# A change to a kernel

A Trainium2 kernel in Tile. Each change is traced through the code before it is run; then its result is given, and at the end why.

## The kernel

This version passes the check below.

~~~python
from contextlib import ExitStack
import concourse.bass as bass
import concourse.tile as tile
from concourse import mybir, bass_isa
from concourse.bass import ds
from concourse.ap import dram_disjoint_views
from concourse.masks import make_identity, make_upper_triangular
from concourse._compat import with_exitstack
F32 = mybir.dt.float32
BF16 = mybir.dt.bfloat16
I32 = mybir.dt.int32
U32 = mybir.dt.uint32
I16 = mybir.dt.int16
AF = mybir.ActivationFunctionType
ALU = mybir.AluOpType
AX = mybir.AxisListType
P = 128
QMAX = 127.0
MAGIC = 12582912.0
LN_EPS = 1e-5
@with_exitstack
def adaln_ffn_kernel(
    ctx: ExitStack,
    tc: tile.TileContext,
    xT: bass.AP,
    langs: bass.AP,
    small: bass.AP,
    w_gate: bass.AP,
    w_up: bass.AP,
    w_down: bass.AP,
    w_gate_T: bass.AP,
    w_up_T: bass.AP,
    w_down_T: bass.AP,
    W1: bass.AP,
    b1: bass.AP,
    W2: bass.AP,
    b2: bass.AP,
    gamma: bass.AP,
    beta: bass.AP,
    Wr: bass.AP,
    Wx: bass.AP,
    out: bass.AP,
):
    nc = tc.nc
    B, _, KC, S = xT.shape
    T = B * S
    NL1, D, A = W1.shape
    E = Wr.shape[1]
    I = w_gate_T.shape[1] // KC
    LR = (small.shape[1] - 2 * D - 2) // KC
    R = 16
    NL0 = LR // R
    NJ = S // P
    NT = T // P
    NM = (I + P - 1) // P
    rows = [min(P, I - m * P) for m in range(NM)]
    assert D == KC * P and S == 512 and LR <= P and rows[-1] % 32 == 0 and A % 32 == 0 and A < P
    const = ctx.enter_context(tc.tile_pool(name="const", bufs=1))
    dram = ctx.enter_context(tc.tile_pool(name="dram", bufs=1, space=bass.MemoryType.DRAM))
    psum = None
    def bank(name):
        return psum.tile([P, 512], F32, tag="ps", name=name)
    ident = const.tile([P, P], F32, name="ident")
    make_identity(nc, ident)
    pcol = const.tile([P, 1], F32, name="pcol")
    nc.gpsimd.iota(pcol, pattern=[[0, 1]], base=0, channel_multiplier=1, allow_small_or_imprecise_dtypes=True)
    def act_scale(top, sig, name):
        scale = const.tile([P, 1], F32, name=f"{name}_scale")
        nc.vector.tensor_scalar(scale, sig, top, 1.0 / QMAX, ALU.mult, ALU.mult)
        inv = const.tile([P, 1], F32, name=f"{name}_inv")
        nc.vector.reciprocal(inv, scale)
        return scale, inv
    ROW = D + 4
    CAP = T + P
    lists = dram.tile([E * CAP + P, ROW], F32, name="lists")
    own_rows = dram_disjoint_views(lists, 2 * NT)
    rt = ctx.enter_context(tc.tile_pool(name="rt", bufs=1))
    pad = rt.tile([P, ROW], F32, name="pad")
    nc.vector.memset(pad, 0.0)
    nc.gpsimd.iota(pad[:, D : D + 1].bitcast(I32), pattern=[[0, 1]], base=T, channel_multiplier=1)
    upper = rt.tile([P, P], BF16, name="upper")
    make_upper_triangular(nc, upper, diag=False)
    ones = rt.tile([P, P], BF16, name="ones")
    nc.vector.memset(ones, 1.0)
    iot = rt.tile([P, NJ, E], F32, name="iot")
    nc.gpsimd.iota(iot, pattern=[[0, NJ], [1, E]], base=0, channel_multiplier=0, allow_small_or_imprecise_dtypes=True)
    start = rt.tile([P, NJ, E], F32, name="start")
    nc.gpsimd.iota(
        start, pattern=[[0, NJ], [CAP, E]], base=0, channel_multiplier=0, allow_small_or_imprecise_dtypes=True
    )
    half = rt.tile([P, NJ], F32, name="half")
    nc.vector.memset(half, -0.5)
    sofar = rt.tile([P, E], BF16, name="sofar")
    nc.vector.memset(sofar, 0.0)
    full = NM - 1
    last = rows[-1]
    assert 2 * last == P and KC == 2
    with tc.tile_pool(name="l0", bufs=1) as l0, tc.tile_pool(name="vp", bufs=2) as vp, tc.tile_pool(
        name="adw", bufs=2
    ) as adw:
        wgT = l0.tile([P, KC, I], BF16, name="wgT")
        wuT = l0.tile([P, KC, I], BF16, name="wuT")
        wdT = l0.tile([P, NM, D], BF16, name="wdT")
        swg = l0.tile([P, NM], F32, name="swg")
        swu = l0.tile([P, NM], F32, name="swu")
        swd = l0.tile([P, KC], F32, name="swd")
        x_sb = l0.tile([P, B, KC, S], F32, name="x_sb")
        yq = l0.tile([P, B, KC, S], BF16, name="yq")
        HB = B // 2
        PAIR = (2 * full + 1) * S
        lower = l0.tile([P, HB // 2 * PAIR], F32, name="lower")
        upper_ = l0.tile([P, HB // 2 * PAIR], F32, name="upper_")
        NY = 2 * KC * S
        spots = [lower[:, HB // 2 * PAIR - (3 - k) * NY :][:, :NY] for k in range(3)]
        spots.append(upper_[:, HB // 2 * PAIR - NY :])
        y_pairs = [sp.rearrange("p (z c t) -> p z c t", z=2, c=KC) for sp in spots]
        hmax = l0.tile([P, HB, NM], F32, name="hmax")
        def h_pair(k):
            return (lower if k < HB // 2 else upper_)[:, k % 2 * PAIR : (k % 2 + 1) * PAIR]
        def h_full(k):
            return h_pair(k)[:, : 2 * full * S].rearrange("p (m z t) -> p m z t", z=2, t=S)
        def h_last(k):
            return h_pair(k)[:, 2 * full * S :]
        def rounded(dst, src, inv):
            v = vp.tile([P, 3 * S], I16, tag="v", name="v")
            shape = list(src.shape)[1:]
            n = shape[0] if len(shape) == 1 else shape[0] * shape[1]
            v = v[:, :n] if len(shape) == 1 else v[:, :n].rearrange("p (a b) -> p a b", b=shape[1])
            nc.scalar.activation(v, src, AF.Copy, scale=inv)
            return lambda: nc.vector.tensor_scalar(dst, v, QMAX, -QMAX - 1.0, ALU.min, ALU.max)
        batches = [dict() for _ in range(B)]
        langs_sb = l0.tile([P, HB + 2 * B], I32, name="langs_sb")
        wr = l0.tile([P, KC, E], F32, name="wr")
        def fetch_adapter(b):
            st = batches[b]
            l = nc.sync.value_load(langs_sb[0:1, HB + B + b : HB + B + b + 1], min_val=0, max_val=NL1 - 1)
            st["w1"] = w1 = adw.tile([P, KC, A], F32, name="w1")
            nc.sync.dma_start(w1, W1[ds(l, 1)].rearrange("o (c p) a -> p (o c) a", p=P))
            st["w2"] = w2 = adw.tile([A + 1, D], F32, name="w2")
            nc.sync.dma_start(w2[:A], W2[ds(l, 1)].rearrange("o a h -> (o a) h"))
            nc.sync.dma_start(w2[A : A + 1], b2[ds(l, 1)])
            st["b1c"] = b1c = adw.tile([A, 1], F32, name="b1c")
            nc.sync.dma_start(b1c, b1[ds(l, 1)].rearrange("o a -> a o"))
            st["gam"] = gam = adw.tile([P, D], F32, name="gam")
            nc.sync.dma_start(gam, gamma[ds(l, 1)].rearrange("o d -> (o d)").partition_broadcast(P))
            st["bet"] = bet = adw.tile([P, D], F32, name="bet")
            nc.sync.dma_start(bet, beta[ds(l, 1)].rearrange("o d -> (o d)").partition_broadcast(P))
        with tc.tile_pool(name="hw", bufs=1) as hw, tc.tile_pool(
            name="wide", bufs=4, space=bass.MemoryType.PSUM
        ) as wide, tc.manual_schedule():
            def banks(name):
                return wide.tile([P, 2 * S], F32, tag="pw", name=name)
            HR = P // 2
            assert LR == HR
            nc.scalar.dma_start(langs_sb, langs)
            small_sb = hw.tile([P, KC * LR + D + 2 + D], F32, name="small_sb")
            nc.sync.dma_start(small_sb, small)
            aT = small_sb[:, : KC * LR].rearrange("p (c r) -> p c r", r=LR)
            bT = small_sb[:, KC * LR :][:, :D]
            clips = small_sb[:, KC * LR + D :][:, :2]
            emb_sb = small_sb[:NL0, KC * LR + D + 2 :]
            taken = 0
            def piece(w, a, b):
                nonlocal taken
                raw = upper_[:, taken : taken + a * b]
                taken += a * b
                nc.sync.dma_start(raw, w)
                return raw.rearrange("p (a b) -> p a b", b=b)
            for b in range(4):
                nc.sync.dma_start(x_sb[:, b], xT[b])
            raw_g = piece(w_gate, NM, D)
            for b in range(4, B):
                nc.sync.dma_start(x_sb[:, b], xT[b])
            raw_u = piece(w_up, NM, D)
            raw_gT = piece(w_gate_T, KC, I)
            raw_uT = piece(w_up_T, KC, I)
            raw_d = piece(w_down, KC, I)
            raw_dT = piece(w_down_T, NM, D)
            assert taken <= HB // 2 * PAIR - NY
            nc.sync.dma_start(wr, Wr.rearrange("(c p) e -> p c e", p=P))
            nc.sync.dma_start(lists[E * CAP :], pad)
            sig = hw.tile([P, 2], F32, name="sig")
            nc.scalar.activation(sig, clips, AF.Sigmoid)
            warm = hw.tile([P, 2], F32, name="warm")
            nc.scalar.activation(warm, sig, AF.Silu)
            idf = hw.tile([P, HB + B], F32, name="idf")
            nc.vector.tensor_copy(idf, langs_sb[:, : HB + B])
            prow = hw.tile([P, 1], F32, name="prow")
            nc.vector.tensor_copy(prow[:HR], pcol[:HR])
            nc.vector.tensor_scalar(prow[HR:], pcol[HR:], float(HR), None, ALU.subtract)
            off = hw.tile([P, HB], F32, name="off")
            nc.vector.tensor_scalar(off, idf[:, :HB], float(R), prow, ALU.mult, ALU.subtract)
            low = hw.tile([P, HB], F32, name="low")
            nc.vector.tensor_scalar(low, off, 0.0, None, ALU.is_le)
            mask = hw.tile([P, HB], F32, name="mask")
            nc.vector.scalar_tensor_tensor(mask, off, -float(R), low, ALU.is_gt, ALU.mult)
            hot = hw.tile([NL0, B], F32, name="hot")
            nc.vector.tensor_scalar(hot, idf[:NL0, HB:], pcol[:NL0], None, ALU.is_equal)
            emb = hw.tile([P, KC, B], F32, name="emb")
            pe = banks("pe")
            for c in range(KC):
                nc.tensor.matmul(
                    pe[:, c * B : (c + 1) * B], lhsT=emb_sb[:, c * P : (c + 1) * P], rhs=hot, start=True, stop=True
                )
            nc.vector.tensor_copy(emb.rearrange("p c b -> p (c b)"), pe[:, : KC * B])
            ymax = hw.tile([P, HB], F32, name="ymax")
            def abs_max(dst, src):
                nc.vector.tensor_reduce(dst, src, AX.X, ALU.max, apply_absolute_value=True)
            def lora_in(k):
                pr = banks("pr")
                for c in range(KC):
                    for z in range(2):
                        nc.tensor.matmul(
                            pr[z * HR : (z + 1) * HR, :S],
                            lhsT=aT[:, c],
                            rhs=x_sb[:, 2 * k + z, c],
                            start=c == 0,
                            stop=c == KC - 1,
                        )
                t = hw.tile([P, S], F32, tag="t", bufs=2, name="t")
                nc.scalar.activation(t, pr[:, :S], AF.Copy, scale=mask[:, k : k + 1])
                return t
            def lora_out(k, t):
                for c in range(KC):
                    py = banks("py")
                    for z in range(2):
                        zs = slice(z * HR, (z + 1) * HR)
                        nc.tensor.matmul(
                            py[:, z * S : (z + 1) * S], lhsT=bT[zs, c * P : (c + 1) * P], rhs=t[zs], start=True, stop=True
                        )
                    for z in range(2):
                        b = 2 * k + z
                        nc.scalar.activation(
                            y_pairs[k][:, z, c], py[:, z * S : (z + 1) * S], AF.Identity, bias=emb[:, c, b : b + 1]
                        )
            def row_scales(name, raw, scale):
                top = hw.tile(list(scale.shape), F32, name=f"top_{name}")
                abs_max(top, raw)
                nc.vector.tensor_scalar(scale, top, 1.0 / QMAX, None, ALU.mult)
                inv = hw.tile(list(scale.shape), F32, name=f"inv_{name}")
                nc.vector.reciprocal(inv, scale)
                return inv
            def across(pi, at, col, n):
                nc.tensor.transpose(pi[:, at : at + n], col.to_broadcast([n, P]), ident[:n, :n])
            def spread(inv):
                pi = banks("pi")
                for m in range(NM):
                    across(pi, m * P, inv[: rows[m], m : m + 1], rows[m])
                return pi
            def weight_in(name, raw_T, pi):
                wq = hw.tile([P, KC, I], I16, tag="wq", bufs=2, name=f"wq_{name}")
                nc.vector.tensor_tensor(wq, raw_T, pi[:, :I].unsqueeze(1).to_broadcast([P, KC, I]), ALU.mult)
                return wq.rearrange("p c i -> p (c i)")
            def abs_max_all(dst, stats, name):
                own = hw.tile([P, 1], F32, name=name)
                nc.vector.tensor_reduce(own, stats, AX.X, ALU.max)
                pi = banks("pi")
                across(pi, 0, own, P)
                nc.vector.tensor_reduce(dst, pi[:, :P], AX.X, ALU.max)
            ts = {0: lora_in(0)}
            for k in range(HB):
                if k + 1 < HB:
                    ts[k + 1] = lora_in(k + 1)
                if k == 0:
                    inv_g = row_scales("g", raw_g, swg)
                elif k == 3:
                    inv_u = row_scales("u", raw_u, swu)
                    pi_g = spread(inv_g)
                    wq_g = weight_in("g", raw_gT, pi_g)
                lora_out(k, ts.pop(k))
                abs_max(ymax[:, k : k + 1], y_pairs[k].rearrange("p z c t -> p (z c t)"))
            nc.scalar.copy(wgT.rearrange("p c i -> p (c i)"), wq_g)
            ytop = hw.tile([P, 1], F32, name="ytop")
            abs_max_all(ytop, ymax, "ytop_own")
            pi_u = spread(inv_u)
            sx, rx = act_scale(ytop, sig[:, 0:1], "x")
            def round_y(b):
                return rounded(
                    yq[:, b].rearrange("p c t -> p (c t)"), y_pairs[b // 2][:, b % 2].rearrange("p c t -> p (c t)"), rx
                )
            for w_scale in (swg, swu):
                nc.vector.tensor_scalar(w_scale, w_scale, sx, None, ALU.mult)
            first = round_y(0)
            second = round_y(1)
            wq_u = weight_in("u", raw_uT, pi_u)
            first()
            nc.vector.tensor_copy(wuT.rearrange("p c i -> p (c i)"), wq_u)
            second()
            def gate_chunk(k, m, by_pool):
                ms = slice(m * P, (m + 1) * P)
                h = h_full(k)[:, m].rearrange("p z t -> p (z t)")
                pg, pu = banks("pg"), banks("pu")
                for p, w in ((pg, wgT), (pu, wuT)):
                    for c in range(KC):
                        for z in range(2):
                            nc.tensor.matmul(
                                p[:, z * S : (z + 1) * S],
                                lhsT=w[:, c, ms],
                                rhs=yq[:, 2 * k + z, c],
                                start=c == 0,
                                stop=c == KC - 1,
                            )
                finish(h, pg, pu, m, by_pool)
            def finish(h, pg, pu, m, by_pool):
                n = h.shape[1]
                g = hw.tile([P, 2 * S], F32, bufs=3, tag="g", name="g")[:, :n]
                nc.scalar.activation(g, pg[:, :n], AF.Silu, scale=swg[:, m : m + 1])
                if by_pool:
                    u = hw.tile([P, 2 * S], F32, bufs=2, tag="u", name="u")
                    nc.scalar.activation(u, pu[:, :n], AF.Copy, scale=swu[:, m : m + 1])
                    nc.gpsimd.tensor_tensor(h, u, g, ALU.mult)
                else:
                    nc.vector.scalar_tensor_tensor(h, pu[:, :n], swu[:, m : m + 1], g, ALU.mult, ALU.mult)
            def last_chunk(k):
                pg, pu = banks("pg"), banks("pu")
                for p, w in ((pg, wgT), (pu, wuT)):
                    for c in range(KC):
                        for z in range(2):
                            nc.tensor.matmul(
                                p[z * last : (z + 1) * last, :S],
                                lhsT=w[:, c, full * P :],
                                rhs=yq[:, 2 * k + z, c],
                                start=c == 0,
                                stop=c == KC - 1,
                            )
                finish(h_last(k), pg, pu, full, False)
            def chunk_max(k, m):
                src = h_last(k) if m == full else h_full(k)[:, m].rearrange("p z t -> p (z t)")
                abs_max(hmax[:, k, m : m + 1], src)
            for k in range(HB):
                later = [b for b in (2 * k + 2, 2 * k + 3) if b < B]
                gate_chunk(k, 0, True)
                gate_chunk(k, 1, False)
                gate_chunk(k, 2, True)
                seconds = [round_y(b) for b in later]
                chunk_max(k, 0)
                chunk_max(k, 1)
                for second in seconds:
                    second()
                gate_chunk(k, 4, True)
                gate_chunk(k, 3, False)
                chunk_max(k, 2)
                last_chunk(k)
                chunk_max(k, 3)
                chunk_max(k, full)
                chunk_max(k, 4)
                if k == 0:
                    inv_d = row_scales("d", raw_d, swd)
                    fetch_adapter(0)
                    fetch_adapter(1)
                elif k == 1:
                    pi = banks("pi")
                    for c in range(KC):
                        across(pi, c * P, inv_d[:, c : c + 1], P)
                    wq_d = hw.tile([P, NM, D], I16, tag="wqd", name="wq_d")
                    nc.vector.tensor_tensor(wq_d, raw_dT, pi[:, :D].unsqueeze(1).to_broadcast([P, NM, D]), ALU.mult)
                    nc.vector.tensor_copy(wdT.rearrange("p m h -> p (m h)"), wq_d.rearrange("p m h -> p (m h)"))
            htop = l0.tile([P, 1], F32, name="htop")
            abs_max_all(htop, hmax.rearrange("p b k -> p (b k)"), "htop_own")
            sh, rh = act_scale(htop, sig[:, 1:2], "h")
            nc.vector.tensor_scalar(swd, swd, sh, None, ALU.mult)
        psum = ctx.enter_context(tc.tile_pool(name="psum", bufs=8, space=bass.MemoryType.PSUM))
        with tc.tile_pool(name="ad", bufs=2) as ad:
            ha_sb = [ad.tile([A + 1, S], F32, bufs=1, name=f"ha{k}") for k in range(2)]
            for ha in ha_sb:
                nc.gpsimd.memset(ha[A : A + 1], 1.0)
            flat = yq.rearrange("p b c t -> p (b c t)")
            hq_sb = [
                flat[:, k * full * S : (k + 1) * full * S].rearrange("p (m t) -> p m t", t=S) for k in range(2)
            ]
            hl_sb = [flat[:, (2 * full + k) * S : (2 * full + k + 1) * S] for k in range(2)]
            def quantise(b):
                batches[b]["hq"] = hq = hq_sb[b % 2]
                batches[b]["x"] = x_sb[:, b]
                h = h_full(b // 2)[:, :, b % 2]
                for m0, m1 in ((0, 1), (1, 3), (3, 5)) if b == 0 else ((0, 3), (3, 5)):
                    rounded(hq[:, m0:m1], h[:, m0:m1], rh)()
                if b % 2 == 0:
                    rounded(hl_sb[b // 2 % 2], h_last(b // 2), rh)()
            def down_and_add(b):
                hq, xb = batches[b].pop("hq"), batches[b]["x"]
                zs = slice(b % 2 * last, (b % 2 + 1) * last)
                for c in range(KC):
                    pd = bank("pd")
                    cs = slice(c * P, (c + 1) * P)
                    for m in range(full):
                        nc.tensor.matmul(pd, lhsT=wdT[:, m, cs], rhs=hq[:, m], start=m == 0, stop=False)
                    nc.tensor.matmul(pd, lhsT=wdT[zs, full, cs], rhs=hl_sb[b // 2 % 2][zs], start=False, stop=True)
                    nc.vector.scalar_tensor_tensor(xb[:, c], pd, swd[:, c : c + 1], xb[:, c], ALU.mult, ALU.add)
            def adapter_in(b):
                st = batches[b]
                ph = bank("ph")
                for c in range(KC):
                    nc.tensor.matmul(
                        ph[:A], lhsT=st["w1"][:, c], rhs=st["x"][:, c], start=c == 0, stop=c == KC - 1
                    )
                st["ha"] = ha = ha_sb[b % 2]
                nc.scalar.activation(ha[:A], ph[:A], AF.Relu, bias=st["b1c"])
            def turn_x(b):
                batches[b]["xtok"] = xtok = ad.tile([P, NJ, D], F32, name="xtok")
                for j in range(0, NJ, 2):
                    pt = bank("pt2")
                    for k in range(2):
                        for c in range(KC):
                            nc.tensor.transpose(
                                pt[:, k * D + c * P : k * D + (c + 1) * P],
                                batches[b]["x"][:, c, (j + k) * P : (j + k + 1) * P],
                                ident,
                            )
                    nc.scalar.copy(xtok[:, j : j + 2].rearrange("p t d -> p (t d)"), pt)
                nc.sync.dma_start(out[b * S : (b + 1) * S].rearrange("(j p) d -> p j d", p=P), xtok)
            def adapter_out_and_moments(b):
                st = batches[b]
                st["row"] = row = ad.tile([P, NJ, ROW], F32, bufs=3, name="row")
                mv = ad.tile([P, NJ, 2], F32, name="mv")
                for j in range(0, NJ, 2):
                    pz = bank("pz")
                    for k in range(2):
                        nc.tensor.matmul(
                            pz[:, k * D : (k + 1) * D],
                            lhsT=st["ha"][:, (j + k) * P : (j + k + 1) * P],
                            rhs=st["w2"],
                            start=True,
                            stop=True,
                        )
                    nc.vector.tensor_tensor(
                        row[:, j : j + 2, :D], pz.rearrange("p (k d) -> p k d", d=D), st["xtok"][:, j : j + 2], ALU.add
                    )
                    for k in range(2):
                        sq = ad.tile([P, 6], F32, bufs=4, name="sq")
                        nc.vector.bn_stats(sq, row[:, j + k, :D])
                        nc.vector.bn_aggr(mv[:, j + k], sq)
                va = ad.tile([P, NJ], F32, name="va")
                nc.vector.tensor_scalar(va, mv[:, :, 1], LN_EPS, None, ALU.add)
                r0 = ad.tile([P, NJ], F32, name="r0")
                nc.gpsimd.tensor_tensor(r0, va, half, ALU.pow)
                for j in range(NJ):
                    z = row[:, j, :D]
                    nc.vector.scalar_tensor_tensor(z, z, mv[:, j, 0:1], st["gam"], ALU.subtract, ALU.mult)
                st["va"], st["r0"] = va, r0
            def norm(b):
                st = batches[b]
                row, va, r0 = st["row"], st["va"], st["r0"]
                q = ad.tile([P, NJ], F32, name="q")
                nc.vector.tensor_tensor(q, r0, r0, ALU.mult)
                nc.vector.tensor_tensor(q, q, va, ALU.mult)
                nc.vector.tensor_scalar(q, q, -0.5, 1.5, ALU.mult, ALU.add)
                rstd = ad.tile([P, NJ], F32, name="rstd")
                nc.vector.tensor_tensor(rstd, r0, q, ALU.mult)
                for j in range(NJ):
                    z = row[:, j, :D]
                    nc.vector.scalar_tensor_tensor(z, z, rstd[:, j : j + 1], st["bet"], ALU.mult, ALU.add)
            def turn_z(b):
                st = batches[b]
                st["zT"] = zT = ad.tile([P, KC, S], F32, name="zT")
                for c in range(KC):
                    pt = bank("pt3")
                    for j in range(NJ):
                        nc.tensor.transpose(
                            pt[:, j * P : (j + 1) * P], st["row"][:, j, c * P : (c + 1) * P], ident
                        )
                    nc.scalar.copy(zT[:, c], pt)
            def choose(b):
                st = batches[b]
                pl = bank("pl")
                for j in range(NJ):
                    for c in range(KC):
                        nc.tensor.matmul(
                            pl[:, j * E : (j + 1) * E],
                            lhsT=st["zT"][:, c, j * P : (j + 1) * P],
                            rhs=wr[:, c],
                            start=c == 0,
                            stop=c == KC - 1,
                        )
                lg = ad.tile([P, NJ, E], F32, name="lg")
                nc.vector.tensor_copy(lg.rearrange("p t e -> p (t e)"), pl[:, : NJ * E])
                top = ad.tile([P, NJ, 8], F32, name="top")
                idx = ad.tile([P, NJ, 8], U32, name="idx")
                for j in range(NJ):
                    nc.vector.max(top[:, j], lg[:, j])
                    nc.vector.max_index(idx[:, j], top[:, j], lg[:, j])
                idxf = ad.tile([P, NJ, 2], F32, name="idxf")
                nc.vector.tensor_copy(idxf, idx[:, :, 0:2])
                st["hot"] = hot = [ad.tile([P, NJ, E], F32, name=f"hot{k}") for k in range(2)]
                for k in range(2):
                    nc.vector.tensor_tensor(
                        hot[k], iot, idxf[:, :, k : k + 1].to_broadcast([P, NJ, E]), ALU.is_equal
                    )
                st["both"] = both = ad.tile([P, NJ, E], BF16, name="both")
                nc.vector.tensor_tensor(both, hot[0], hot[1], ALU.add)
                gap = ad.tile([P, NJ], F32, name="gap")
                nc.vector.tensor_tensor(gap, top[:, :, 0], top[:, :, 1], ALU.subtract)
                th = ad.tile([P, NJ], F32, name="th")
                nc.scalar.activation(th, gap, AF.Tanh, scale=0.5)
                row = st["row"]
                nc.gpsimd.iota(
                    row[:, :, D : D + 1].bitcast(I32), pattern=[[P, NJ]], base=b * S, channel_multiplier=1
                )
                nc.vector.tensor_scalar(row[:, :, D + 1], th, 0.5, 0.5, ALU.mult, ALU.add)
                nc.vector.tensor_scalar(row[:, :, D + 2], th, -0.5, 0.5, ALU.mult, ALU.add)
                nc.vector.tensor_copy(row[:, :, D + 3], idxf[:, :, 0])
            def hand_out(b):
                st = batches[b]
                both, hot = st["both"], st["hot"]
                pr = bank("prank")
                rank = pr[:, : NJ * E]
                nc.tensor.matmul(rank, lhsT=upper, rhs=both.rearrange("p t e -> p (t e)"), start=True, stop=False)
                for j in range(NJ):
                    rj = pr[:, j * E : (j + 1) * E]
                    for i in range(j):
                        nc.tensor.matmul(rj, lhsT=ones, rhs=both[:, i], start=False, stop=False)
                    nc.tensor.matmul(rj, lhsT=ones, rhs=sofar, start=False, stop=j == NJ - 1)
                grown = ad.tile([P, E], BF16, name="grown")
                with nc.allow_low_precision(reason="counts of at most 32"):
                    nc.vector.tensor_reduce(grown, both.rearrange("p t e -> p e t"), AX.X, ALU.add)
                    nc.vector.tensor_tensor(sofar, sofar, grown, ALU.add)
                place = ad.tile([P, NJ, E], F32, name="place")
                nc.vector.tensor_tensor(
                    place.rearrange("p t e -> p (t e)"), rank, start.rearrange("p t e -> p (t e)"), ALU.add
                )
                slot = ad.tile([P, NJ, 2], F32, name="slot")
                for k in range(2):
                    nc.vector.tensor_tensor(hot[k], hot[k], place, ALU.mult)
                    nc.vector.tensor_reduce(slot[:, :, k], hot[k], AX.X, ALU.add)
                sloti = ad.tile([P, NJ, 2], I32, bufs=3, name="sloti")
                nc.vector.tensor_copy(sloti, slot)
                for j in range(NJ):
                    for k in range(2):
                        nc.gpsimd.indirect_dma_start(
                            out=own_rows[(b * NJ + j) * 2 + k],
                            out_offset=bass.IndirectOffsetOnAxis(ap=sloti[:, j, k : k + 1], axis=0),
                            in_=st["row"][:, j],
                            in_offset=None,
                        )
            with tc.manual_schedule(engines={mybir.EngineType.SP, mybir.EngineType.PE}):
                quantise(0)
                for i in range(B + 3):
                    if 1 <= i <= B:
                        adapter_in(i - 1)
                    if 3 <= i:
                        hand_out(i - 3)
                    if 1 <= i <= B:
                        turn_x(i - 1)
                    if i + 1 < B:
                        quantise(i + 1)
                    if i < B:
                        down_and_add(i)
                    if 2 <= i < B + 2:
                        turn_z(i - 2)
                    if 1 <= i <= B:
                        adapter_out_and_moments(i - 1)
                    if 1 <= i and i + 1 < B:
                        fetch_adapter(i + 1)
                    if 2 <= i < B + 2:
                        choose(i - 2)
                    if 1 <= i <= B:
                        norm(i - 1)
    NBLK = 2 * T // P + E - 1
    pn = bank("pn")
    nc.tensor.matmul(pn[:E, 0:1], lhsT=sofar, rhs=ones[:, 0:1], start=True, stop=True)
    nc.tensor.matmul(pn[0:1, E : 2 * E], lhsT=ones[:, 0:1], rhs=sofar, start=True, stop=True)
    ends = rt.tile([1, E], F32, name="ends")
    nc.vector.tensor_tensor(ends, pn[0:1, E : 2 * E], start[0:1, 0], ALU.add)
    endi = rt.tile([1, E], I32, name="endi")
    nc.vector.tensor_copy(endi, ends)
    for e in range(E):
        r = nc.sync.value_load(endi[0:1, e : e + 1], min_val=e * CAP, max_val=e * CAP + T)
        nc.sync.dma_start(lists[ds(r, P)], pad)
    nb = rt.tile([E, 1], F32, name="nb")
    nc.vector.tensor_scalar(nb, pn[:E, 0:1], 1.0 / P, (P - 1) / (2.0 * P), ALU.mult, ALU.add)
    nc.vector.tensor_scalar(nb, nb, MAGIC, -MAGIC, ALU.add, ALU.add)
    tri = rt.tile([E, E], F32, name="tri")
    make_upper_triangular(nc, tri)
    onesf = rt.tile([E, P], F32, name="onesf")
    nc.vector.memset(onesf, 1.0)
    pc = bank("pc")
    nc.tensor.matmul(pc[:E, 0:1], lhsT=tri, rhs=nb, start=True, stop=True)
    cum = rt.tile([E, 1], F32, name="cum")
    nc.vector.tensor_copy(cum, pc[:E, 0:1])
    NW = 3
    RUN = NBLK // NW
    assert NBLK == NW * RUN
    number = rt.tile([P, NBLK], F32, name="number")
    nc.gpsimd.iota(
        number.rearrange("p (k s) -> p k s", s=NW),
        pattern=[[1, RUN], [RUN, NW]],
        base=0,
        channel_multiplier=0,
        allow_small_or_imprecise_dtypes=True,
    )
    after = rt.tile([E, NBLK], F32, name="after")
    nc.vector.tensor_scalar(after, number[:E], cum, None, ALU.is_ge)
    before_ = rt.tile([E, NBLK], F32, name="before_")
    nc.vector.tensor_scalar(before_, after, nb, None, ALU.mult)
    pe_ = bank("pe_")
    nc.tensor.matmul(pe_[:, :NBLK], lhsT=onesf, rhs=after, start=True, stop=True)
    nc.tensor.matmul(pe_[0:1, P : P + NBLK], lhsT=onesf[:, 0:1], rhs=before_, start=True, stop=True)
    expert = rt.tile([P, NBLK], F32, name="expert")
    nc.vector.tensor_copy(expert, pe_[:, :NBLK])
    first = rt.tile([1, NBLK], F32, name="first")
    nc.vector.tensor_tensor(first, number[0:1], pe_[0:1, P : P + NBLK], ALU.subtract)
    nc.vector.tensor_scalar(first, first, float(P), None, ALU.mult)
    nc.vector.scalar_tensor_tensor(first, expert[0:1], float(CAP), first, ALU.mult, ALU.add)
    nc.vector.tensor_scalar(first, first, float(E * CAP), None, ALU.min)
    wexp = rt.tile([1, NBLK], F32, name="wexp")
    nc.vector.tensor_scalar(wexp, expert[0:1], float(E - 1), None, ALU.min)
    fresh = rt.tile([1, NBLK], F32, name="fresh")
    nc.vector.memset(fresh, 1.0)
    nc.vector.tensor_tensor(fresh[:, NW:], wexp[:, NW:], wexp[:, :-NW], ALU.not_equal)
    steer = rt.tile([1, NBLK, 3], I32, name="steer")
    nc.vector.tensor_copy(steer[:, :, 0], first)
    nc.vector.tensor_scalar(steer[:, :, 1], wexp, float(P), None, ALU.mult)
    nc.vector.tensor_copy(steer[:, :, 2], fresh)
    GU = 2 * I
    AHEAD = 4
    NH = 3
    wsb = ctx.enter_context(tc.tile_pool(name="wsb", bufs=1))
    gu_sb = [wsb.tile([P, KC, GU], F32, name=f"gu{s}") for s in range(NW)]
    dn_sb = [wsb.tile([P, NM, D], F32, name=f"dn{s}") for s in range(NW)]
    hid_sb = [wsb.tile([P, NM, P], F32, name=f"hid{s}") for s in range(NH)]
    for hid in hid_sb:
        nc.gpsimd.memset(hid[:last, full], 0.0)
    mo = ctx.enter_context(tc.tile_pool(name="mo", bufs=3))
    steps = {}
    def fetch_rows(i):
        r = nc.sync.value_load(steer[0:1, i, 0:1], min_val=0, max_val=E * CAP)
        xb = mo.tile([P, ROW], F32, bufs=AHEAD + 4, name="xb")
        nc.sync.dma_start(xb, lists[ds(r, P)])
        steps[i] = dict(xb=xb)
    def fetch_gate_up(i):
        st = steps[i]
        st["w"] = nc.sync.value_load(steer[0:1, i, 1:2], min_val=0, max_val=(E - 1) * P)
        st["f"] = nc.sync.value_load(steer[0:1, i, 2:3], min_val=0, max_val=1)
        st["gu"] = gu_sb[i % NW]
        nc.sync.dma_start(
            st["gu"].rearrange("p c n -> p (c n)"),
            Wx[ds(st["w"], P), : KC * GU],
            cond=st["f"] > 0,
            bounds_check="skip_entire_dma",
        )
    def fetch_down(i):
        st = steps[i]
        st["dn"] = dn_sb[i % NW]
        nc.sync.dma_start(
            st["dn"].rearrange("p m d -> p (m d)"),
            Wx[ds(st["w"], P), KC * GU :],
            cond=st["f"] > 0,
            bounds_check="skip_entire_dma",
        )
    def turn(i):
        st = steps[i]
        xb = st["xb"]
        pt = bank("pt4")
        for c in range(KC):
            nc.tensor.transpose(pt[:, c * P : (c + 1) * P], xb[:, c * P : (c + 1) * P], ident)
        xbT = mo.tile([P, KC, P], F32, name="xbT")
        nc.scalar.copy(xbT.rearrange("p c t -> p (c t)"), pt[:, :D])
        st["xbT"] = xbT
        m0 = mo.tile([P, 1], F32, name="m0")
        nc.vector.tensor_scalar(m0, xb[:, D + 3 : D + 4], expert[:, i : i + 1], None, ALU.is_equal)
        dw = mo.tile([P, 1], F32, name="dw")
        nc.vector.tensor_tensor(dw, xb[:, D + 1 : D + 2], xb[:, D + 2 : D + 3], ALU.subtract)
        wt = mo.tile([P, 1], F32, name="wt")
        nc.vector.scalar_tensor_tensor(wt, dw, m0, xb[:, D + 2 : D + 3], ALU.mult, ALU.add)
        st["wt"] = wt
    def gate_up(i):
        st = steps[i]
        gu, xbT = st["gu"], st["xbT"]
        pa, pb, pd = bank("pga"), bank("pgb"), bank("pgc")
        spots = [(pa, m * P) for m in range(4)] + [(pb, m * P) for m in range(4)] + [(pd, 0), (pd, P), (pd, 2 * P)]
        hid = hid_sb[i % NH]
        g = mo.tile([P, NM, P], F32, name="g")
        for n, (bk, at) in enumerate(spots):
            for c in range(KC):
                nc.tensor.matmul(
                    bk[:, at : at + P], lhsT=gu[:, c, n * P : (n + 1) * P], rhs=xbT[:, c], start=c == 0, stop=c == KC - 1
                )
        nc.scalar.activation(g[:, :4].rearrange("p m t -> p (m t)"), pa, AF.Silu)
        nc.vector.tensor_tensor(
            hid[:, :4].rearrange("p m t -> p (m t)"), pb, g[:, :4].rearrange("p m t -> p (m t)"), ALU.mult
        )
        nc.scalar.activation(g[:, 4], pd[:, :P], AF.Silu)
        nc.vector.tensor_tensor(hid[:, 4], pd[:, P : 2 * P], g[:, 4], ALU.mult)
        nc.scalar.activation(g[last : 2 * last, 5], pd[:last, 2 * P : 3 * P], AF.Silu)
        nc.vector.tensor_tensor(
            hid[last : 2 * last, 5], pd[last : 2 * last, 2 * P : 3 * P], g[last : 2 * last, 5], ALU.mult
        )
        st["hid"] = hid
    def down(i):
        st = steps.pop(i)
        hid, dn = st["hid"], st["dn"]
        po = bank("po")
        for m in range(NM):
            nc.tensor.matmul(po[:, :D], lhsT=hid[:, m], rhs=dn[:, m], start=m == 0, stop=m == NM - 1)
        y = mo.tile([P, D], F32, name="y")
        nc.vector.tensor_scalar(y, po[:, :D], st["wt"], None, ALU.mult)
        nc.gpsimd.indirect_dma_start(
            out=out,
            out_offset=bass.IndirectOffsetOnAxis(ap=st["xb"][:, D : D + 1].bitcast(I32), axis=0),
            in_=y,
            in_offset=None,
            compute_op=ALU.add,
        )
    assert full == 5 and last * 2 == P
    with tc.manual_schedule(engines={mybir.EngineType.SP, mybir.EngineType.PE}):
        fetch_rows(0)
        for i in range(NW):
            if i > 0:
                fetch_rows(i)
            fetch_gate_up(i)
            if i < NW - 1:
                fetch_down(i)
        for i in range(NW, AHEAD):
            fetch_rows(i)
        turn(0)
        for i in range(NBLK):
            gate_up(i)
            if i + AHEAD < NBLK:
                fetch_rows(i + AHEAD)
            if i + NW < NBLK:
                fetch_gate_up(i + NW)
            if i + 1 < NBLK:
                turn(i + 1)
            if i > 0:
                down(i - 1)
            if i + NW - 1 < NBLK:
                fetch_down(i + NW - 1)
        down(NBLK - 1)
_INS = ["L1_cond_W1", "L1_cond_b1", "L1_cond_W2", "L1_cond_b2", "L1_cond_gamma", "L1_cond_beta", "L1_ffn_Wr"]
def kernel(**inputs):
    import numpy as _np
    import concourse.bacc as _bacc
    import concourse.tile as _tile
    from concourse import mybir as _mybir
    from concourse.bass_utils import run_bass_kernel_spmd as _run
    nc = _bacc.Bacc("TRN2", target_bir_lowering=False, num_devices=1)
    arrays, args = {}, {}
    def give(name, a):
        a = _np.ascontiguousarray(a)
        arrays[f"in_{name}_dram"] = a
        args[name] = nc.dram_tensor(f"in_{name}_dram", a.shape, _mybir.dt.from_np(a.dtype), kind="ExternalInput").ap()
    for name in _INS:
        give(name, inputs[name])
    B, S, D = inputs["x"].shape
    give("x", _np.asarray(inputs["x"]).reshape(B, S, D // 128, 128).transpose(0, 3, 2, 1))
    l0, l1 = (_np.asarray(inputs[f"itok_B_0_{n}"]).astype(_np.int32) for n in (3, 8))
    pairs = _np.repeat(l0.reshape(-1, 2).T, 64, axis=0)
    give("languages", _np.concatenate([pairs, _np.tile(_np.concatenate([l0, l1]), (128, 1))], axis=1))
    LR = inputs["L0_cond_lora_A"].shape[0] * inputs["L0_cond_lora_A"].shape[1]
    a = _np.asarray(inputs["L0_cond_lora_A"]).reshape(LR, D // 128, 128).transpose(2, 1, 0).reshape(128, -1)
    b = _np.tile(_np.asarray(inputs["L0_cond_lora_B"]).transpose(0, 2, 1).reshape(LR, D), (128 // LR, 1))
    clips = _np.tile(_np.concatenate([inputs["L0_ffn_clip_x"], inputs["L0_ffn_clip_down"]]), (128, 1))
    emb = _np.asarray(inputs["L0_cond_lang_embed"])
    give("L0_small", _np.concatenate([a, b, clips, _np.tile(emb, (128 // emb.shape[0], 1))], axis=1))
    def chunks(w):
        w = _np.asarray(w)
        if w.shape[0] % 128:
            w = _np.concatenate([w, w[-64:]])
        return w.reshape(-1, 128, w.shape[1]).transpose(1, 0, 2).reshape(128, -1)
    for name in ("w_gate", "w_up", "w_down"):
        w = _np.asarray(inputs[f"L0_ffn_{name}"])
        give(f"L0_ffn_{name}", chunks(w))
        give(f"L0_ffn_{name}_T", chunks(w.T))
    Wg, Wu, Wd = (_np.asarray(inputs[f"L1_ffn_{n}"]) for n in ("Wg", "Wu", "Wd"))
    E, D, I = Wg.shape
    gu = [Wg[..., :512], Wu[..., :512], Wg[..., 512:640], Wu[..., 512:640], Wg[..., 640:], Wu[..., 640:]]
    gu = _np.concatenate(gu, axis=2).reshape(E, D // 128, 128, 2 * I).transpose(0, 2, 1, 3).reshape(E, 128, -1)
    dn = _np.concatenate([Wd[:, :640], Wd[:, 640:], Wd[:, 640:]], axis=1)
    dn = dn.reshape(E, 6, 128, D).transpose(0, 2, 1, 3).reshape(E, 128, -1)
    give("L1_ffn_W", _np.concatenate([gu, dn], axis=2).reshape(E * 128, -1))
    out = nc.dram_tensor("out_0_dram", (B * S + 128, D), _mybir.dt.float32, kind="ExternalOutput").ap()
    order = ["x", "languages", "L0_small"]
    order += [f"L0_ffn_{n}" for n in ("w_gate", "w_up", "w_down", "w_gate_T", "w_up_T", "w_down_T")]
    order += [f"L1_cond_{n}" for n in ("W1", "b1", "W2", "b2", "gamma", "beta")] + ["L1_ffn_Wr", "L1_ffn_W"]
    with _tile.TileContext(nc) as tc:
        adaln_ffn_kernel(tc, *(args[name] for name in order), out)
    r = _run(nc, [arrays], core_ids=[0])
    return r.results[0]["out_0_dram"][: B * S].reshape(B, S, D)
~~~

## The check

Each version is built for the chip and then run in the instruction-level simulator with its race detector on. The run must end, and the outputs must be finite and agree with the reference within bounds. A version can fail by a data race, a semaphore race, a deadlock, NaN or inf, wrong values, a read of memory that it has not written, or a refusal by the build. The simulator fills memory that was never written with NaN and refuses most reads of bytes that still belong to an earlier tile. Tile gives a tile its slot at its first write; tiles of one tag take their slots in the order in which the code first writes them, while other ready work may be reordered; a deadlock over slots is found when the kernel is built. The race detector takes semaphore waits and drains, with what follows from them, as order. Queue order serves between TensorE's matmuls and transposes, except in the row-tile case below; on another engine it does not order a compute instruction's write after an earlier compute instruction's read, whatever the distance. It also counts as data races, when nothing orders them, two engines on one PSUM bank and 32-partition quadrant, reads included; two matmuls from different row tiles of one tiling mode into one bank and quadrant; and two Pool instructions in which different Q7 cores both read or both write the same 16 partitions, the cores being counted from each operand's start partition. A wait on an engine's compute instruction covers its earlier compute instructions. Most reads of SBUF or PSUM bytes last written under another tensor's name are refused, padding included.

## Change 1, to the kernel above

~~~diff
--- before.py
+++ after.py
@@ -578,13 +578,20 @@
     cum = rt.tile([E, 1], F32, name="cum")
     nc.vector.tensor_copy(cum, pc[:E, 0:1])
     NW = 3
-    RUN = NBLK // NW
-    assert NBLK == NW * RUN
+    SURE = 2 * T // P
+    RUN = SURE // NW
     number = rt.tile([P, NBLK], F32, name="number")
     nc.gpsimd.iota(
-        number.rearrange("p (k s) -> p k s", s=NW),
+        number[:, : NW * RUN].rearrange("p (k s) -> p k s", s=NW),
         pattern=[[1, RUN], [RUN, NW]],
         base=0,
+        channel_multiplier=0,
+        allow_small_or_imprecise_dtypes=True,
+    )
+    nc.gpsimd.iota(
+        number[:, NW * RUN :],
+        pattern=[[1, NBLK - NW * RUN]],
+        base=NW * RUN,
         channel_multiplier=0,
         allow_small_or_imprecise_dtypes=True,
     )
@@ -607,6 +614,9 @@
     fresh = rt.tile([1, NBLK], F32, name="fresh")
     nc.vector.memset(fresh, 1.0)
     nc.vector.tensor_tensor(fresh[:, NW:], wexp[:, NW:], wexp[:, :-NW], ALU.not_equal)
+    used = rt.tile([1, 1], I32, name="used")
+    nc.tensor.matmul(pc[0:1, 8:9], lhsT=nb, rhs=onesf[:, 0:1], start=True, stop=True)
+    nc.vector.tensor_copy(used, pc[0:1, 8:9])
     steer = rt.tile([1, NBLK, 3], I32, name="steer")
     nc.vector.tensor_copy(steer[:, :, 0], first)
     nc.vector.tensor_scalar(steer[:, :, 1], wexp, float(P), None, ALU.mult)
@@ -713,19 +723,40 @@
         for i in range(NW, AHEAD):
             fetch_rows(i)
         turn(0)
-        for i in range(NBLK):
+        for i in range(SURE):
             gate_up(i)
             if i + AHEAD < NBLK:
                 fetch_rows(i + AHEAD)
-            if i + NW < NBLK:
-                fetch_gate_up(i + NW)
-            if i + 1 < NBLK:
-                turn(i + 1)
+            fetch_gate_up(i + NW)
+            turn(i + 1)
             if i > 0:
                 down(i - 1)
-            if i + NW - 1 < NBLK:
-                fetch_down(i + NW - 1)
-        down(NBLK - 1)
+            fetch_down(i + NW - 1)
+        down(SURE - 1)
+    n_used = nc.values_load(used[0:1, 0:1], min_val=SURE, max_val=NBLK)
+    with ExitStack() as ifs:
+        for i in range(SURE, NBLK, 2):
+            ifs.enter_context(tc.If(n_used > i))
+            with tc.manual_schedule(engines={mybir.EngineType.SP, mybir.EngineType.PE}):
+                gate_up(i)
+                if i + AHEAD < NBLK:
+                    fetch_rows(i + AHEAD)
+                if i + NW < NBLK:
+                    fetch_gate_up(i + NW)
+                turn(i + 1)
+                gate_up(i + 1)
+                if i + 1 + AHEAD < NBLK:
+                    fetch_rows(i + 1 + AHEAD)
+                if i + 1 + NW < NBLK:
+                    fetch_gate_up(i + 1 + NW)
+                if i + 2 < NBLK:
+                    turn(i + 2)
+                down(i)
+                if i + NW - 1 < NBLK:
+                    fetch_down(i + NW - 1)
+                down(i + 1)
+                if i + NW < NBLK:
+                    fetch_down(i + NW)
 _INS = ["L1_cond_W1", "L1_cond_b1", "L1_cond_W2", "L1_cond_b2", "L1_cond_gamma", "L1_cond_beta", "L1_ffn_Wr"]
 def kernel(**inputs):
     import numpy as _np
~~~

### Trace

1. Hunks, in order.
 - (a) `RUN` becomes `SURE // NW`; the assert on `NBLK` goes. `number` is filled by two Pool iotas.
 - (b) New `used` [1,1] I32 in `rt`, a matmul into `pc[0:1, 8:9]`, and a copy to int.
 - (c) The main loop is cut at `SURE`, losing three guards.
 - (d) `nc.values_load` of `used`, then nested `tc.If(n_used > i)` handling two blocks each. These touch `xb`, `xbT`, `wt`, `g`, `y`, the `ps` banks, and the `gu/dn/hid` slots.

2. Sizes. `y_pairs` has four entries, indexed by `k` in `range(HB)`, and `k == 3` must run for `wq_g`, so HB = 4 and B = 8. That gives T = 4096, SURE = 64, NBLK = 63 + E. The old assert `NBLK == NW * RUN` makes E a multiple of 3, and `nc.vector.max` fills 8 places, so E is 9, 12, 15 or a larger multiple of 3. The exact number is set by inputs that are not printed. For E = 9, NBLK is 72 and the tail is 64..71, an even count. For E = 12 the tail would have 11 blocks and `turn(i + 1)` would ask for `steps[75]`, a build-time KeyError. The unguarded pair is sound for odd E. This stays a residual risk.

3. Hunk (a), E = 9. RUN = 21. The first iota covers columns 0..62 as 21 by 3, value k + 21s: columns 0, 1, 2 hold 0, 21, 42; column 62 holds 62. The second covers columns 63..71 with base 63 and count 9, values 63..71. Is every block number present once? Yes: 0..62, then 63..71. The two writes cover disjoint columns and both start at partition 0, so each Q7 core keeps its own partitions. Every column read by `after` and `first` has been written.

4. Does `fresh` still describe the slots? It compares `wexp[i]` with `wexp[i-3]`, and slot `i % 3` holds exactly block i-3's weights. Column 63 (number 63) is compared with column 60 (number 20): when the experts differ the fetch happens, otherwise the weights are already there. Column 64 against 61 is the same. Block order does not enter this test, so it closes.

5. Hunk (b). `lhsT=nb` is [E,1] and `rhs=onesf[:, 0:1]` is [E,1], so the output is [1,1] and equals the sum of `nb`. Both are F32 in SBUF, written by the two `tensor_scalar`s and the memset. `start=True` clears has_written bits, not data, over the bank (PSUM page of the Trainium skill). Column 0 of `pc` was a finished group, and `cum` has its copy. The matmul writes the same tile that DVE read, a dependency Tile tracks by bank. Row tile and column tile both start at 0, as in the earlier matmul into this bank. VectorE then reads PSUM and writes I32 in SBUF; an integer-valued sum converts exactly.

6. Is `used` inside [64, 72]? `nb` is cnt/128 + 127/256 rounded through MAGIC, that is ceil(cnt/128); cnt = 0 gives 0.496, hence 0. Counts sum to 8192. The sum of ceilings is at least 64 and at most floor((8192 + 9*127)/128) = 72. The bounds `min_val=SURE, max_val=NBLK` hold. Thus numbers 0..63 are always real blocks, and the unconditional part holds exactly those. Skipping number i for i >= n_used loses only padding blocks, whose rows go to the scratch tokens T to T + 127. If n_used is 65, the pair 64/65 runs; 65 has expert E, `first` clamps to E*CAP, and it reads `pad` rows stored there. Their weights columns are zero, and their indices are T to T + 127, inside the output of T + 128 rows.

7. Hunk (c). i = 0: `gate_up(0)`, `fetch_rows(4)`, `fetch_gate_up(3)`, `turn(1)`, `fetch_down(2)`, as before. i = 30: `gate_up(30)`, `fetch_gate_up(33)` into slot 0, just read by block 30; `turn(31)`, `down(29)`, `fetch_down(32)` into slot 2, last read by `down(29)`. i = 63: `gate_up(63)`, `fetch_rows(67)`, `fetch_gate_up(66)`, `turn(64)`, `down(62)`, `fetch_down(65)`, then `down(63)`. The dropped guards would all be true, since 66 < 72 (also 66 < 75 and 66 < 78).

8. Hunk (d), i = 64. `gate_up(64)` reads gu slot 1 and the `xbT` made outside. `fetch_rows(68)`; `fetch_gate_up(67)` refills slot 1 afterwards. `turn(65)` uses the `xb` of 65. `gate_up(65)` uses gu slot 2 and `fetch_gate_up(68)` refills it. `turn(66)`. `down(64)` reads dn slot 1, fetched at i = 62. `fetch_down(66)` goes to slot 0, whose last reader was `down(63)`. `down(65)` reads slot 2, fetched at i = 63; `fetch_down(67)` goes to slot 1 after `down(64)`. Each weight is fetched before its use and after the old reader was traced.

9. Middle, i = 68: `gate_up(68)`, no rows since 72 is out, `fetch_gate_up(71)` into slot 2, `turn(69)`, `gate_up(69)`, `turn(70)`, `down(68)`, `fetch_down(70)`, `down(69)`, `fetch_down(71)`. Rows 70 and 71 came at i = 66. Last, i = 70: `gate_up(70)`, `turn(71)`, `gate_up(71)`, no `turn(72)`, `down(70)`, `down(71)`, no fetches. No index passes 71.

10. Could a tag run out, as two blocks are now processed before a `down`? `wt` has 3 slots: at i = 64 blocks 64, 65, 66 are live before `down(64)`, exactly 3; at i = 66 the live ones are 66, 67, 68, again 3. The next `wt` comes only after both downs. `xb` has 8: 64..69 are live at most, 6. `hid` has 3 buffers: 64 in 1, 65 in 2. `xbT` 66 follows `gate_up(64)` and `gate_up(65)`, fine. PSUM: 3 + 1 + 3 + 1 banks is 8, then `po` takes the bank of `pga`(64), whose reader is an ACT instruction that waits on nothing later. No cycle of slots.

11. Do values cross the branches safely? `st["w"]` and `st["f"]` of block 66 are loaded before the first If and used in it; those of 68 are loaded in the first and used in the second. The Ifs are nested by `ExitStack`, so each later body is reached only through the earlier ones: every tile, register and DMA used was produced on the path taken. If a branch is not taken, outstanding fetches simply have no reader. n_used is one value for all levels and thresholds rise, so nesting loses nothing. How Tile balances semaphores on the untaken side is in unseen builder code, and the Trainium skill does not say.

12. The accumulating `indirect_dma_start` into `out`: the DMA page warns that an accumulate beside another access of the same bytes loses data. All go to the one tensor `out` through the Tile-tracked AP, so each waits for the previous one, inside an If too. `used` adds one small tile; no space sum is needed.

13. Weighing. No data, index or slot fault was found. The riskiest new access is block 66's prefetch outside the If with its use inside; it closes by nested dominance and by `fetch_down(66)` following `down(63)`. Residual risks are an even E, which would break the build at `turn(i + 1)`, and the builder's treatment of nested Ifs with manual schedules. The forecast is a pass.

Verdict before the run: it passes the check (chance of passing: 76 in 100).

### Result

The version deadlocked.

~~~text
DeadlockException: Deadlock detected!
Tile xbT_8337 (needed by I-8269, BassTileConditionalBlock from kernel.py::737) is waiting for a slot of tag 'xbT' (without tag= or offset=, a tile's tag is its name) of pool 'mo' (bufs=3); only 2 of that tag's slots are held (by xbT_8045, xbT_8234), but this control-flow block can't start until as many are free as its body uses.
If the tiles on a line above must be live at the same time, raise bufs= for their tag or give some of them another tag.
  line 806, in kernel: with _tile.TileContext(nc) as tc:
~~~

## Trying a fix

A conditional block from line 737, the `with ExitStack() as ifs:` statement, cannot start: `xbT_8337` lacks a slot, and `xbT_8045` and `xbT_8234` hold two of three. Step 10 counted straight-line lifetimes. `turn(64)` runs outside, but its tile is read inside the first If; `turn(i + 2)` makes block 66's tile for the second. A crossing tile likely stays held until the inner block ends, so the holders are likely 64 and 66. The second body makes 67 and 68, with one slot left. The nested `tc.If` line sets this off. `wt` crosses identically, and `xb` collects every tail block. A repair must cover these holds: one slot per tail block, `NBLK - SURE`, does so and keeps the prefetch that moving `turn` would lose.

~~~diff
--- before.py
+++ after.py
@@ -635,5 +635,5 @@
     def fetch_rows(i):
         r = nc.sync.value_load(steer[0:1, i, 0:1], min_val=0, max_val=E * CAP)
-        xb = mo.tile([P, ROW], F32, bufs=AHEAD + 4, name="xb")
+        xb = mo.tile([P, ROW], F32, bufs=max(AHEAD + 4, NBLK - SURE), name="xb")
         nc.sync.dma_start(xb, lists[ds(r, P)])
         steps[i] = dict(xb=xb)
@@ -664,5 +664,5 @@
         for c in range(KC):
             nc.tensor.transpose(pt[:, c * P : (c + 1) * P], xb[:, c * P : (c + 1) * P], ident)
-        xbT = mo.tile([P, KC, P], F32, name="xbT")
+        xbT = mo.tile([P, KC, P], F32, bufs=NBLK - SURE, name="xbT")
         nc.scalar.copy(xbT.rearrange("p c t -> p (c t)"), pt[:, :D])
         st["xbT"] = xbT
@@ -671,5 +671,5 @@
         dw = mo.tile([P, 1], F32, name="dw")
         nc.vector.tensor_tensor(dw, xb[:, D + 1 : D + 2], xb[:, D + 2 : D + 3], ALU.subtract)
-        wt = mo.tile([P, 1], F32, name="wt")
+        wt = mo.tile([P, 1], F32, bufs=NBLK - SURE, name="wt")
         nc.vector.scalar_tensor_tensor(wt, dw, m0, xb[:, D + 2 : D + 3], ALU.mult, ALU.add)
         st["wt"] = wt
~~~

Every tail block now has its own `xb`, `xbT` and `wt` slot, so holds across nested Ifs cannot exhaust them. For E = 9 that is eight each; `xbT` grows by 5 KiB per partition, small beside the `wsb` tiles, and `xb` keeps its eight. The other rotating tags, `g`, `m0`, `dw`, `y` and `ps`, stay within one body. A later fault in nested waits or registers may still show, but a pass is likelier. Chance of passing: 72 in 100.

The patched version passed the check.

The pass confirms that more slots end the deadlock; the patched version was not run on a chip. The patch cures the fault, keeping the nested Ifs and the prefetch at the price of SBUF space. Which blocks own the two held tiles stays a reading. No run tested the `wt` and `xb` edits alone, and at E = 9 the `xb` edit changes nothing, `NBLK - SURE` being `AHEAD + 4`.

## Why change 1 failed

As the message puts it, this control-flow block can't start until as many of the tag's slots are free as its body uses. A slot held for a reader inside that block cannot come free by waiting for the block to start. On the reading above, block 66's tile is such a slot for the second If, and block 64's stays held as well, because the second If is nested in the first, which reads it. In the kernel before change 1 the loop was straight-line, so each tile's slot was taken and released singly, and three sufficed.

On a chip. The build stops while the instructions are being ordered, so no program exists and nothing reaches a chip.

The trace in hindsight. Step 10 went wrong. It asked "Could a tag run out", then counted live tiles as in straight-line code and ended "No cycle of slots". For `wt` at i = 66 it counted only 66, 67 and 68, leaving out block 64's tile, which was made before the Ifs, is read inside the first and, on that reading, is still held when the second has to start. For `xbT` it wrote only "`xbT` 66 follows `gate_up(64)` and `gate_up(65)`, fine". An If is scheduled as a discrete unit, so a tile that crosses into it has to be counted against what its body needs.

Reuse inside a body is not the fault in itself: the first body asks `bank` for ten tiles of tag `ps`, with eight slots, and the patched version passes.

Step 11 saw the values crossing the branch and asked only whether they had been produced, never whether they pinned a slot. Step 13 then reported that no slot fault was found and called block 66's weight prefetch the riskiest access, though `gu_sb` and `dn_sb` are fixed tiles that take no slot in a body.

Step 2's risk of a missing `steps[i + 1]` did not occur, since the build got as far as scheduling.

To carry over. Do not count on reusing a crossing tile's slot inside the block that reads it.
